# Layernormed causal cross-attention, residual and top-one mixture-of-experts layer

A Trainium2 kernel in raw Bass, and a series of changes to it. Each change is traced through the code, then its result is given.

The kernel walks over B batches, and each `iteration(b)` runs 64 score tiles while it prepares batch `b + 1` and finishes batch `b - 1` at fixed step numbers such as `AT_PROJ` and `AT_LOGITS`. The tensor engine transposes, projects and multiplies into three PSUM tensors: `scores_ps`, `attn_ps` and `misc_ps`. The scalar and vector engines empty those banks, and GpSimd normalises rows, scales V and scatters tokens into per-expert regions in DRAM. After the batches a routing plan is formed, and 128-row tiles are loaded, multiplied by their expert and stored to the output rows. All order between engines comes from semaphores, many of whose counts grow by batch, block or tile.

## The inputs

The reference program's inputs, by name, type and shape:

~~~text
x: float32 [8, 512, 256]
ctx_1024: float32 [8, 512, 256]
g_xattn: float32 [1]
g_ffn: float32 [1]
L0_xattn_w_q: float32 [256, 256]
L0_xattn_b_q: float32 [256]
L0_xattn_w_k: float32 [256, 256]
L0_xattn_b_k: float32 [256]
L0_xattn_w_v: float32 [256, 256]
L0_xattn_b_v: float32 [256]
L0_xattn_w_o: float32 [256, 256]
L0_xattn_b_o: float32 [256]
L0_ffn_gate_w: float32 [8, 256]
L0_ffn_expert_w: float32 [8, 256, 256]
~~~

## The kernel

This version passes the check below. Parts that the changes do not touch are left out, as marked.

~~~python
from contextlib import ExitStack
import concourse.bass as bass
from concourse import mybir
ALU = mybir.AluOpType
ACT = mybir.ActivationFunctionType
F32 = mybir.dt.float32
F32R = mybir.dt.float32r
BF16 = mybir.dt.bfloat16
I32 = mybir.dt.int32
U32 = mybir.dt.uint32
AX_X = mybir.AxisListType.X
P = 128
EPS = 1e-5
NEG = -1e30
def bank_uses(short, pairs, banks):
    use, at = [], 0
    for is_short in short:
        for g in range(pairs):
            use.append(at)
            at += 1 if not is_short or g % 2 else 0
    last = {u: n for n, u in enumerate(use)}
    before = [last[u - banks] if u >= banks else last[at + u - banks] - len(use) for u in use]
    assert at % banks == 0
    return [u % banks for u in use], before
def attention_moe_kernel(nc, x, ctx, g_xattn, g_ffn, w_q, b_q, w_k, b_k, w_v, b_v, w_o, b_o,
                         gate_w, expert_w, out):
    B, T, D = x.shape
    E = gate_w.shape[0]
    HD = 16
    KD = D // P
    TT = T // P
    NT = B * TT
    PAIRS = P // (2 * HD)
    KB = 64
    NKB = T // KB
    TILES = KD * NKB * PAIRS
    BLOCKS = KD * NKB
    BANKS = 4
    RING = 4
    LAG = 3
    SCALE = HD ** -0.5
    WEIGHT_DMAS = 4 + 2 * KD + 2 + 1 + 2
    STACK_DMAS = 2 * 2 * 4
    assert SCALE == 0.25 and KD == 2 and NKB == 8 and TT == 4 and E == 8 and B >= 3
    ROW = D + 4
    ID, MEAN, VAR, RSTD = D, D + 1, D + 2, D + 3
    REGION = B * T + P
    SLOTS = 8
    STEPS = -(-(NT + E) // SLOTS)
    ROUTE_STEPS = 6
    ROUTED = STEPS * SLOTS
    KEY_BLOCKS = 0, 7, 1, 6, 2, 5, 3, 4
    SHORT = [T - KB * kb <= T // 2 for _ in range(KD) for kb in KEY_BLOCKS]
    BANK_OF, READ_BEFORE = bank_uses(SHORT, PAIRS, BANKS)
    AT_CTX = 0, 1
    AT_PROJ = (7, 9), (12, 15), (33, 36), (43, 46)
    AT_XHAT = 28, 24
    AT_V = (49, 52), (57, 60)
    AT_Y = (17, 19), (20, 23)
    AT_X1T = 29, 31
    AT_GATE, AT_LOGITS, AT_RANK = 37, 43, 51
    AT_ATTN = 43, 11
    AT_X_STATS = 8, 13, 15, 19
    AT_X_VAR = 22, 25
    AT_X1_STATS = 25, 26, 27, 29
    AT_X1_VAR = 31, 32
    LO_LATER = 2
    AT_EXPERT = 22, 28, 33, 38, 44, 50, 55, 60
    EXPERT_BANK = 1, 0, 0, 0, 0, 1, 1, 1
    PROJ_BANK = 0, 1, 0, 0
    PROJ = ("k", 0), ("k", 1), ("q", 0), ("q", 1)
    def queries(kb):
        return T - KB * kb
    def natural(v):
        return v.rearrange("p (kb i) -> p kb i", i=KB)
    def split_order(v, j):
        if PROJ[j][0] == "k":
            return v.rearrange("p (i kb) -> p kb i", kb=NKB)
        return natural(v)
    with ExitStack() as es:
        def score_columns(n, width):
            half = T // 2 * (n % 2) if SHORT[n // PAIRS] else 0
            return scores_ps[:, BANK_OF[n], half:half + width]
        def sb(name, shape, dt=F32):
            return es.enter_context(nc.sbuf_tensor(name, shape, dt))
        def sem(name):
            return es.enter_context(nc.semaphore(name))
# ... lines 88 to 111 left out
        gates = sb("gates", [P, 2])
        identity = sb("identity", [P, P])
        identity_bf = sb("identity_bf", [P, P], BF16)
        causal_bf = sb("causal_bf", [P, KB], BF16)
        minus_half = sb("minus_half", [P, TT])
        stats = sb("stats", [P, TT, 6])
        mean_var = sb("mean_var", [P, TT, 2])
        var_eps = sb("var_eps", [P, TT])
        rstd = sb("rstd", [P, TT])
        ln_fence = sb("ln_fence", [P, 1])
        x1_bn = sb("x1_bn", [P, TT, 6])
        x1_eps = sb("x1_eps", [P, TT])
        gate_rows = sb("gate_rows", [E, D])
        gateT = sb("gateT", [P, KD, E])
        expert_rows = split[:].rearrange("p j h t -> p (j h t)").bitcast(F32).rearrange(
            "p (e d) -> p e d", d=D)
        expertT = sb("expertT", [P, KD, E, D])
        first_wins = sb("first_wins", [P, TT, E])
        x1_rows = sb("x1_rows", [P, TT, ROW])
        x1T = sb("x1T", [P, KD, T])
        gate_mean = sb("gate_mean", [E, 1])
        best = sb("best", [P, TT])
        ranked = sb("ranked", [P, TT, E])
# ... lines 135 to 144 left out
        ones_bf = sb("ones_bf", [P, P], BF16)
        padding = sb("padding", [P, ROW])
        thresholds = sb("thresholds", [1, E, NT])
        upto = sb("upto", [1, E, E])
        tile_no = sb("tile_no", [1, ROUTED, E])
        past = sb("past", [1, E, NT])
        tiles_of = sb("tiles_of", [1, E])
        tiles_upto = sb("tiles_upto", [1, E, E])
        ends = sb("ends", [1, E])
        shared = sb("shared", [E, 2 * ROUTED * E])
        logitsT = shared[:, 0:T]
        ended = shared[0:1, 0:ROUTED * E].rearrange("p (r e) -> p r e", e=E)
        ended_tiles = shared[0:1, ROUTED * E:].rearrange("p (r e) -> p r e", e=E)
        expert_f = sb("expert_f", [1, ROUTED])
        first_tile = sb("first_tile", [1, ROUTED])
        in_region = sb("in_region", [1, ROUTED])
        row_f = sb("row_f", [1, ROUTED])
        tile_expert = sb("tile_expert", [1, ROUTED], I32)
        tile_row = sb("tile_row", [1, ROUTED], I32)
        pad_row = sb("pad_row", [1, E], I32)
        rows_in = sb("rows_in", [P, SLOTS, ROW])
        v_flat = v_rows[:].rearrange("p a k g d -> p (a k g d)")
        h_rows = v_flat[:, 0:SLOTS * D].rearrange("p (s d) -> p s d", d=D)
        hT = v_flat[:, SLOTS * D:(SLOTS + 4) * D].rearrange("p (s k t) -> p s k t", s=4, k=KD)
        scores_ps = es.enter_context(nc.psum_tensor("scores_ps", [P, BANKS, T], F32))
        attn_ps = es.enter_context(nc.psum_tensor("attn_ps", [P, KD, T], F32))
        misc_ps = es.enter_context(nc.psum_tensor("misc_ps", [P, 2, T], F32))
        split_dram = nc.dram_tensor("split_dram", [B, 4, 2, P, T], F32, kind="Internal").ap()
        regions = nc.dram_tensor("regions", [E * REGION + P, ROW], F32, kind="Internal").ap()
# ... lines 174 to 255 left out
        def _(sp):
            def on_all(v):
                return v.rearrange("(a n) -> a n", a=1).partition_broadcast(P)
            def load_x(c):
                sp.dma_start(x_ring[:, bass.ds(TT * (c % 4), TT), :],
                             x_t[bass.ds(c, 1)].rearrange("a p t d -> (a p) t d")).then_inc(x_loaded, 16)
            def load_ctx(c):
                sp.dma_start(ctx_in[:], ctx_t[bass.ds(c, 1)].rearrange("a p t d -> (a p) t d"))\
                    .then_inc(ctx_loaded, 16)
            def store_split(c, j):
                sp.wait_ge(proj_lo[j], c + 1)
                sp.wait_ge(proj_hi[j], c + 1)
                sp.dma_start(split_dram[bass.ds(c, 1), j].rearrange("a h p t -> (a p) h t"),
                             split[:, j].bitcast(F32)).then_inc(split_stored[PROJ[j][1]], 16)
            def load_stack(c, h):
                for a, stack in enumerate((kstack[h], qstack[h])):
                    for head in range(2):
                        for prod in range(4):
                            part = prod % 2 if a == 0 else prod // 2
                            src = split_dram[bass.ds(c, 1), 2 * a + h, part].rearrange(
                                "a (g s d) t -> s (a d) g t", s=2, d=HD)[head]
                            row = 64 * head + HD * prod
                            dst = stack[row:row + HD, :, head, :] if a == 0 else stack[row:row + HD, :, :]
                            sp.dma_start(dst.bitcast(F32), src).then_inc(stack_loaded[h], 16)
# ... lines 280 to 335 left out
            def load_tile(i, s, first):
                at = sp.value_load(tile_row[0:1, bass.ds(SLOTS * i + s, 1)], min_val=0,
                                   max_val=E * REGION)
                if not first:
                    sp.wait_ge(row_stored[s], 16 * i)
                sp.dma_start(rows_in[:, s, :], regions[bass.ds(at, P), :]).then_inc(tile_loaded[s], 16)
# ... lines 342 to 349 left out
        def _(pool):
# ... lines 351 to 353 left out
            nc.gpsimd.memset(minus_half[:], -0.5).then_inc(consts_zeroed, 1)
            pool.wait_ge(consts_zeroed, 1)
            for m in (identity, identity_bf):
                nc.gpsimd.affine_select(out=m[:], in_=m[:], compare_op=ALU.not_equal, fill=1.0, base=0,
                                        pattern=[[-1, P]], channel_multiplier=1)
            for rows, base, done in ((P, KB, consts_zeroed), (KB, 0, consts_ready)):
# ... lines 360 to 362 left out
                last.then_inc(done, 1)
                pool.wait_ge(done, 2 if rows == P else 1)
            nc.gpsimd.iota(ids[:], pattern=[[P, NT]], base=0, channel_multiplier=1)
            for t in range(TT):
# ... lines 367 to 370 left out
            nc.gpsimd.iota(thresholds[:], pattern=[[0, E], [P, NT]], base=0, channel_multiplier=0,
                           allow_small_or_imprecise_dtypes=True)
            nc.gpsimd.iota(tile_no[:], pattern=[[1, ROUTED], [0, E]], base=0, channel_multiplier=0,
                           allow_small_or_imprecise_dtypes=True)
            nc.gpsimd.memset(padding[:], 0.0)
# ... lines 376 to 378 left out
            nc.gpsimd.memset(ones_bf[:], 1.0).then_inc(consts_zeroed, 1)
            pool.wait_ge(consts_zeroed, 3)
            nc.gpsimd.iota(padding[:, ID:ID + 1].bitcast(U32), pattern=[[0, 1]], base=B * T,
                           channel_multiplier=1).then_inc(padding_ready, 1)
            nc.gpsimd.affine_select(out=upto[:], in_=upto[:], compare_op=ALU.is_ge, fill=0.0, base=0,
                                    pattern=[[1, E], [-1, E]], channel_multiplier=0)
            nc.gpsimd.affine_select(out=earlier_bf[:], in_=earlier_bf[:], compare_op=ALU.is_gt, fill=0.0,
                                    base=0, pattern=[[1, P]], channel_multiplier=-1)\
                .then_inc(consts_ready, 1)
            pool.wait_ge(padding_ready, 1)
            pool.dma_start(regions[E * REGION:E * REGION + P, :], padding[:]).then_inc(regions_stored, 16)
            def rstd_of(c):
                pool.wait_ge(ln_var_eps, c + 1)
                nc.gpsimd.tensor_tensor(rstd[:], var_eps[:], minus_half[:], ALU.pow).then_inc(ln_rstd, 1)
            def x_row(c, t):
                return x_ring[:, bass.ds(TT * (c % 4) + t, 1), :].rearrange("p a d -> p (a d)")
            def centre(c, ts):
                if 0 in ts:
                    for k in range(KD):
                        pool.wait_ge(xhatT_filled[k], c)
                for t in ts:
                    last = nc.gpsimd.tensor_tensor(xhat[:, t, :], x_row(c, t),
                                                   mean_var[:, t, 0:1].to_broadcast([P, D]), ALU.subtract)
                if TT - 1 in ts:
                    last.then_inc(x_centred, 1)
            def normalise_x(c, ts):
                if 0 in ts:
                    pool.wait_ge(x_centred, c)
                    pool.wait_ge(ln_rstd, c + 1)
                for t in ts:
                    last = nc.gpsimd.tensor_tensor(xhat[:, t, :], xhat[:, t, :],
                                                   rstd[:, t:t + 1].to_broadcast([P, D]), ALU.mult)
                if TT - 1 in ts:
                    last.then_inc(xhat_ready, 1)
            def residual(c, ts):
                if 0 in ts:
                    pool.wait_ge(xhat_ready, c + 1)
                for t in ts:
                    last = nc.gpsimd.tensor_tensor(x_row(c, t), x_row(c, t), bo_all[:], ALU.add)
                if TT - 1 in ts:
                    last.then_inc(resid_ready, 1)
            def x1_rstd_of(c):
                pool.wait_ge(x1_var_eps, c + 1)
                nc.gpsimd.tensor_tensor(x1_rows[:, :, RSTD], x1_eps[:], minus_half[:], ALU.pow)\
                    .then_inc(x1_rstd, 1)
            def scatter(c, t):
                if t == 0:
                    pool.wait_ge(padding_ready, 1)
                    pool.wait_ge(dest_ready, c + 1)
                    pool.wait_ge(x1_rstd, c + 1)
                nc.gpsimd.indirect_dma_start(
                    regions[:, :], bass.IndirectOffsetOnAxis(ap=dest[:, t:t + 1], axis=0),
                    x1_rows[:, t, :], None).then_inc(regions_stored, 16)
            def scale_v(b, blk):
                if blk < 0:
                    b, blk = b - 1, blk + BLOCKS
                pool.wait_ge(zinv_done, BLOCKS * b + blk + 1)
                if not (isinstance(b, int) and BLOCKS * b + blk < RING):
                    pool.wait_ge(pv_done, BLOCKS * b + blk - RING + 1)
                if blk == 0:
                    pool.wait_ge(v_copied[0], b + 1)
                    pool.wait_ge(v_copied[1], b + 1)
                h, kb = blk // NKB, KEY_BLOCKS[blk % NKB]
                slot = blk % RING
# ... lines 443 to 447 left out
            def iteration(b, first=False, ln=True):
                for blk in range(BLOCKS):
# ... lines 450 to 462 left out
                    if blk in (14, 15) and not first:
                        for t in range(2):
                            scatter(b - 1, 2 * (blk - 14) + t)
            pool.wait_ge(wo_scaled, 1)
            rstd_of(0)
            rstd_of(1)
# ... lines 469 to 479 left out
            for t in range(TT):
                scatter(B - 1, t)
            def store_tile(count, s):
                pool.wait_ge(padding_ready, 1)
                pool.wait_ge(row_ready[s], count)
                nc.gpsimd.indirect_dma_start(
                    out_rows, bass.IndirectOffsetOnAxis(ap=rows_in[:, s, ID:ID + 1].bitcast(U32), axis=0),
                    rows_in[:, s, 0:D], None, bounds_check=last_id, oob_is_err=False)\
                    .then_inc(row_stored[s], 16)
            last_id = nc.gpsimd.to_reg(B * T - 1)
            with pool.Fori(1, STEPS + 1) as count:
                for s in range(SLOTS):
                    store_tile(count, s)
        @block.tensor
        def _(pe):
            def transposes(bank, source, k):
                for t in range(TT):
                    last = nc.tensor.transpose(bank[:, P * t:P * (t + 1)],
                                               source[:, t, P * k:P * (k + 1)], identity[:])
                return last
            def transpose_ctx(c, k):
                if k == 0:
                    pe.wait_ge(ctx_loaded, 16 * (c + 1))
                    if not (isinstance(c, int) and c < 2):
                        pe.wait_ge(seen_ready, c - 1)
                    elif c == 1:
                        pe.wait_ge(proj_lo[3], c)
                transposes(misc_ps[:, k], ctx_in, k).then_inc(ctxT_filled[k], 1)
            def transpose_xhat(c, k):
                pe.wait_ge(xhat_ready, c + 1)
                if k == 1 or isinstance(c, int) and c < 2:
                    pe.wait_ge(proj_lo[k], c + 1)
                else:
                    pe.wait_ge(y_added[1], c - 1)
                transposes(misc_ps[:, k], xhat, k).then_inc(xhatT_filled[k], 1)
            def project(c, j, k):
                a, m = PROJ[j]
                src, w = (ctxT, wk) if a == "k" else (xhatT, wq)
                if k == 0:
                    for i in range(KD):
                        pe.wait_ge(ctxT_copied[i] if a == "k" else xhatT_copied[i], c + 1)
                    if j == 3:
                        pe.wait_ge(proj_lo[2], c + 1)
                half = nc.tensor.matmul(misc_ps[:, PROJ_BANK[j], :], w[:, k, P * m:P * (m + 1)], src[:, k, :],
                                        start=(k == 0), stop=(k == KD - 1))
                if k == KD - 1:
                    half.then_inc(proj_filled[j], 1)
            def project_v(c, i, t):
                if t == 0:
                    if i == 1:
                        pe.wait_ge(v_copied[0], c + 1)
                    elif not (isinstance(c, int) and c == 0):
                        pe.wait_ge(attn_copied[0], c)
                cols = slice(P * (2 * i + t), P * (2 * i + t + 1))
                for k in range(KD):
                    last = nc.tensor.matmul(attn_ps[:, 0, D * t:D * (t + 1)], ctxT[:, k, cols],
                                            wv[:, k, :], start=(k == 0), stop=(k == KD - 1))
                if t == 1:
                    last.then_inc(v_filled[i], 1)
            def project_out(c, i, t, bank_free=None, count=0):
                if t == 0:
                    if i == 0:
                        for h in range(KD):
                            pe.wait_ge(attn_copied[h], c + 1)
                    else:
                        pe.wait_ge(bank_free, count)
                cols = slice(P * (2 * i + t), P * (2 * i + t + 1))
                for h in range(KD):
                    last = nc.tensor.matmul(y_banks[i][:, D * t:D * (t + 1)], attnT[:, h, cols],
                                            wo[:, h, :], start=(h == 0), stop=(h == KD - 1))
                if t == 1:
                    last.then_inc(y_filled[i], 1)
            def keys_of(h, g, kb):
                return kstack[h][:, g].rearrange("p s (i kb) -> p (s i) kb", kb=NKB)[:, :, kb]
            def transpose_x1(c, k, bank_free=None, count=0):
                for i in range(2):
                    pe.wait_ge(y_added[i], c + 1)
                if k == 1 and bank_free is not None:
                    pe.wait_ge(bank_free, count)
                transposes((attn_ps[:, 1], misc_ps[:, 1])[k], x1_rows, k).then_inc(x1T_filled[k], 1)
            def gate(c):
                for k in range(KD):
                    pe.wait_ge(x1T_copied[k], c + 1)
                for k in range(KD):
                    last = nc.tensor.matmul(attn_ps[0:E, 1, :], gateT[:, k, :], x1T[:, k, :],
                                            start=(k == 0), stop=(k == KD - 1))
                last.then_inc(logitsT_filled, 1)
            def logits(c, bank_free=None, count=0):
                pe.wait_ge(gateT_copied, 1)
                pe.wait_ge(logitsT_copied, c + 1)
                if bank_free is not None:
                    pe.wait_ge(bank_free, count)
                for t in range(TT):
                    last = nc.tensor.transpose(misc_ps[:, 1, E * t:E * (t + 1)],
                                               logitsT[:, P * t:P * (t + 1)], identity[0:E, 0:E])
                last.then_inc(logits_filled, 1)
            def ranks(c, bank_free, count):
                pe.wait_ge(bank_free, count)
                pe.wait_ge(onehot_ready, c + 1)
                pe.wait_ge(seen_ready, c + 1)
                out_all = misc_ps[:, 0, 0:TT * E]
                nc.tensor.matmul(out_all, earlier_bf[:], onehot[:].rearrange("p t e -> p (t e)"),
                                 start=True, stop=False)
                nc.tensor.matmul(out_all.rearrange("p (t e) -> p t e", t=TT), ones_bf[:],
                                 seen[:].unsqueeze(1).to_broadcast([P, TT, E]), start=False, stop=False)
                for t in range(TT - 1):
                    after = TT - 1 - t
                    last = nc.tensor.matmul(
                        misc_ps[:, 0, E * (t + 1):E * TT].rearrange("p (t e) -> p t e", t=after),
                        ones_bf[:], onehot[:, t:t + 1, :].to_broadcast([P, after, E]),
                        start=False, stop=(t == TT - 2))
                last.then_inc(rank_filled, 1)
            def transpose_expert(e):
                for k in range(KD):
                    for f in range(KD):
                        last = nc.tensor.transpose(
                            misc_ps[:, EXPERT_BANK[e], D * k + P * f:D * k + P * (f + 1)],
                            expert_rows[:, KD * e + f, P * k:P * (k + 1)], identity[:])
                last.then_inc(expertT_filled, 1)
            def score(b, n, first):
                blk, g = divmod(n, PAIRS)
                h, kb = blk // NKB, KEY_BLOCKS[blk % NKB]
                L = queries(kb)
# ... lines 603 to 621 left out
            def times_v(b, blk, first=False):
# ... lines 623 to 625 left out
                if kb == 0:
                    if h == 0:
                        pe.wait_ge(v_copied[1], b + 1)
                    elif not first:
                        pe.wait_ge(logitsT_copied, b)
                pe.wait_ge(v_scaled_done, BLOCKS * b + blk + 1)
                slot = blk % RING
# ... lines 633 to 702 left out
            for n in range(TILES):
                if n == 4:
                    pe.wait_ge(weights_in, 16 * WEIGHT_DMAS)
                    pe.wait_ge(wq_scaled, 2)
                    pe.wait_ge(gateT_copied, 1)
                prepare(0, n)
            pe.wait_ge(zeros_ready, 1)
# ... lines 710 to 727 left out
            def transpose_h(i, s):
                pe.wait_ge(h_ready[s], i + 1)
                for k in range(KD):
                    last = nc.tensor.transpose(hT_banks[s % 4][:, P * k:P * (k + 1)],
                                               h_rows[:, s, P * k:P * (k + 1)], identity[:])
                last.then_inc(hT_filled[s], 1)
            def times_expert(i, s, first):
                e = pe.value_load(tile_expert[0:1, bass.ds(SLOTS * i + s, 1)], min_val=0, max_val=E - 1)
                pe.wait_ge(hT_copied[s], i + 1)
                if s >= 4:
                    pe.wait_ge(expert_read[s - 4], i + 1)
                elif not first:
                    pe.wait_ge(expert_read[s + 4], i)
                for k in range(KD):
                    last = nc.tensor.matmul(expert_banks[s % 4], hT[:, s % 4, k, :],
                                            expertT[:, k, bass.ds(e, 1), :].rearrange("p a f -> p (a f)"),
                                            start=(k == 0), stop=(k == KD - 1))
                last.then_inc(expert_filled[s], 1)
            pe.wait_ge(plan_ready, 2)
            transpose_h(0, 0)
            def step(i, first=False, last=False):
                for s in range(SLOTS):
                    if s < SLOTS - 1:
                        transpose_h(i, s + 1)
                    elif not last:
                        transpose_h(i + 1, 0)
                    times_expert(i, s, first)
            step(0, first=True)
            with pe.Fori(1, STEPS - 1) as i:
                step(i)
            step(STEPS - 1, last=True)
        @block.scalar
        def _(act):
            act.wait_ge(gateT_filled, 1)
            nc.scalar.copy(gateT[:].rearrange("p k e -> p (k e)"), attn_ps[:, 0, 0:KD * E])\
                .then_inc(gateT_copied, 1)
            act.wait_ge(weights_in, 16 * WEIGHT_DMAS)
            nc.scalar.activation(gates[:], gates_in[:], ACT.Tanh).then_inc(gates_ready, 1)
            nc.scalar.mul(wq[:], wq[:], SCALE).then_inc(wq_scaled, 1)
            nc.scalar.mul(bq[:], bq[:], SCALE).then_inc(wq_scaled, 1)
            act.wait_ge(wq_scaled, 2)
            def copy(dst, src, filled, count, copied):
                act.wait_ge(filled, count)
                nc.scalar.copy(dst, src).then_inc(copied, 1)
            def split_hi(c, j):
                a, m = PROJ[j]
                act.wait_ge(proj_filled[j], c + 1)
                if not (isinstance(c, int) and c == 0):
                    act.wait_ge(split_stored[m], 32 * c)
                nc.scalar.activation(split_order(split[:, j, 0, :], j), natural(misc_ps[:, PROJ_BANK[j], :]),
                                     ACT.Identity,
                                     bias=(bk if a == "k" else bq)[:, m:m + 1]).then_inc(proj_hi[j], 1)
            def copy_attn(b, h):
                act.wait_ge(pv_done, BLOCKS * b + NKB * (h + 1))
                nc.scalar.copy(attnT[:, h, :], attn_ps[:, h, :]).then_inc(attn_copied[h], 1)
            def exps(b, n, first):
                blk, g = divmod(n, PAIRS)
                slot = blk % RING
                act.wait_ge(max_done, TILES * b + n + 1)
                if g == 0 and not (first and blk < RING):
                    act.wait_ge(pv_done, BLOCKS * b + blk - RING + 1)
                L = queries(KEY_BLOCKS[blk % NKB])
                nc.scalar.activation(probs[:, slot, g, 0:L], score_columns(n, L), ACT.Exp,
                                     bias=neg_max[:, slot, g:g + 1],
                                     accum_out=z_sum[:, slot, g:g + 1]).then_inc(exp_done, 1)
            def prepare(c, n):
                if n == AT_CTX[0]:
                    if not (isinstance(c, int) and c == 0):
                        act.wait_ge(v_filled[1], c)
                    copy(ctxT[:, 0, :], misc_ps[:, 0, :], ctxT_filled[0], c + 1, ctxT_copied[0])
                if n == AT_XHAT[0]:
                    if not (isinstance(c, int) and c == 0):
                        act.wait_ge(proj_filled[3], c)
                    copy(xhatT[:, 0, :], misc_ps[:, 0, :], xhatT_filled[0], c + 1, xhatT_copied[0])
                for j in range(4):
                    if n == AT_PROJ[j][1]:
                        split_hi(c, j)
            def copy_x1T(c, k):
                copy(x1T[:, k, :], (attn_ps[:, 1, :], misc_ps[:, 1, :])[k], x1T_filled[k], c + 1,
                     x1T_copied[k])
            def copy_logits(c):
                copy(logitsT, attn_ps[0:E, 1, :], logitsT_filled, c + 1, logitsT_copied)
            def copy_expert(e):
                act.wait_ge(expertT_filled, e + 1)
                nc.scalar.activation(expertT[:, :, e, :],
                                     misc_ps[:, EXPERT_BANK[e], :].rearrange("p (k f) -> p k f", k=KD), ACT.Copy,
                                     scale=gates[:, 1:2]).then_inc(expertT_copied, 1)
            def iteration(b, first=False, last=False):
                for n in range(TILES):
                    if not last:
                        prepare(b + 1, n)
# ... lines 819 to 824 left out
                    if n == AT_GATE and not first:
                        copy_logits(b - 1)
                    if n == AT_ATTN[0]:
                        copy_attn(b, 0)
                    exps(b, n, first)
            for n in range(TILES):
                prepare(0, n)
            iteration(0, first=True)
            with act.Fori(1, B - 1) as b:
                iteration(b)
            iteration(B - 1, last=True)
            copy_attn(B - 1, 1)
            for k in range(KD):
                copy_x1T(B - 1, k)
            copy_logits(B - 1)
            with act.Fori(0, STEPS) as i:
                for s in range(SLOTS):
                    copy(hT[:, s % 4].rearrange("p k t -> p (k t)"), hT_banks[s % 4], hT_filled[s], i + 1,
                         hT_copied[s])
        @block.vector
        def _(dve):
            for h in range(KD):
                nc.vector.memset(kstack[h][0:64, :, 1, :].bitcast(F32), 0.0)
                nc.vector.memset(kstack[h][64:128, :, 0, :].bitcast(F32), 0.0)
            nc.vector.memset(v_rows[:], 0.0).then_inc(zeros_ready, 1)
            dve.wait_ge(experts_in, 16)
            nc.vector.reduce_sum(gate_mean[:], gate_rows[:], AX_X).then_inc(gate_step, 1)
            dve.wait_ge(gate_step, 1)
            nc.vector.tensor_scalar(gate_mean[:], gate_mean[:], 1.0 / D, None, ALU.mult)\
                .then_inc(gate_step, 1)
            dve.wait_ge(gate_step, 2)
            nc.vector.tensor_scalar(gate_rows[:], gate_rows[:], gate_mean[:], None, ALU.subtract)\
                .then_inc(gate_centred, 1)
            dve.wait_ge(gates_ready, 1)
            nc.vector.tensor_scalar(wo[:], wo[:], gates[:, 0:1], None, ALU.mult)
            nc.vector.tensor_scalar(bo_all[:], bo_all[:], gates[:, 0:1], None, ALU.mult)\
                .then_inc(wo_scaled, 1)
            def tile_stats(c, t, row):
                nc.vector.bn_stats(stats[:, t, :], row)
            def split_lo(c, j):
                a, m = PROJ[j]
                dve.wait_ge(proj_hi[j], c + 1)
                nc.vector.scalar_tensor_tensor(
                    split_order(split[:, j, 1, :], j), natural(misc_ps[:, PROJ_BANK[j], :]),
                    (bk if a == "k" else bq)[:, m:m + 1],
                    split_order(split[:, j, 0, :], j).bitcast(F32), ALU.add, ALU.subtract).then_inc(proj_lo[j], 1)
            def copy_v(c, i, s):
                if s == 0:
                    dve.wait_ge(v_filled[i], c + 1)
                for head in range(2):
                    dst = v_rows[64 * head:64 * (head + 1), bass.ds(c % 2, 1),
                                 4 * i + s:4 * i + s + 3:2, :, HD * head:HD * (head + 1)]
                    src = attn_ps[64 * s:64 * (s + 1), 0, :].rearrange(
                        "p (t g s d) -> p s t g d", t=2, s=2, d=HD)[:, head]
                    bias = bv_all[64 * s:64 * (s + 1)].rearrange(
                        "p t (g s d) -> p s t g d", s=2, d=HD)[:, head]
                    last = nc.vector.tensor_tensor(dst.rearrange("p a t g d -> p (a t) g d"), src,
                                                   bias, ALU.add)
                if s == 1:
                    last.then_inc(v_copied[i], 1)
            def add_y(b, i):
                dve.wait_ge(y_filled[i], b + 1)
                if i == 0:
                    dve.wait_ge(resid_ready, b + 1)
                    dve.wait_ge(regions_stored, 16 * TT * b + 16)
                nc.vector.tensor_tensor(x1_rows[:, 2 * i:2 * i + 2, 0:D],
                                        y_banks[i].rearrange("p (t d) -> p t d", t=2),
                                        x_ring[:, bass.ds(TT * (b % 4) + 2 * i, 2), :], ALU.add)\
                    .then_inc(y_added[i], 1)
            def after(c, k):
                dve.wait_ge(route, ROUTE_STEPS * c + k)
            def finish(c, n):
                for i in range(2):
                    if n == AT_Y[i][1]:
                        add_y(c, i)
                if n in AT_X1_STATS:
                    t = AT_X1_STATS.index(n)
                    if t == 0:
                        dve.wait_ge(y_added[0], c + 1)
                        dve.wait_ge(y_added[1], c + 1)
                        nc.vector.tensor_copy(x1_rows[:, :, ID].bitcast(U32),
                                              ids[:, bass.ds(TT * c, TT)])
                    last = nc.vector.bn_stats(x1_bn[:, t, :], x1_rows[:, t, 0:D])
                    if t == TT - 1:
                        last.then_inc(x1_stats, 1)
                logits = misc_ps[:, 1, 0:TT * E].rearrange("p (t e) -> p t e", t=TT)
                rank = misc_ps[:, 0, 0:TT * E].rearrange("p (t e) -> p t e", t=TT)
                def over_experts(v):
                    return v.unsqueeze(2).to_broadcast([P, TT, E])
                if n == AT_X1_VAR[0]:
                    dve.wait_ge(x1_stats, c + 1)
                    nc.vector.memset(ln_fence[:], 0.0)
                    for t in range(TT):
                        last = nc.vector.bn_aggr(x1_rows[:, t, MEAN:VAR + 1], x1_bn[:, t, :])
                    last.then_inc(x1_mean_var, 1)
                if n == AT_X1_VAR[1]:
                    dve.wait_ge(x1_mean_var, c + 1)
                    nc.vector.tensor_scalar(x1_eps[:], x1_rows[:, :, VAR], EPS, None, ALU.add)\
                        .then_inc(x1_var_eps, 1)
                if n == AT_LOGITS:
                    dve.wait_ge(logits_filled, c + 1)
                    nc.vector.reduce_max(best[:], logits, AX_X).then_inc(route, 1)
                if n == AT_LOGITS + 1:
                    after(c, 1)
                    nc.vector.tensor_tensor(ranked[:], logits, over_experts(best[:]), ALU.is_equal)\
                        .then_inc(logits_read, 1)
                    dve.wait_ge(logits_read, c + 1)
# ... lines 932 to 958 left out
            def maxes(b, n, first):
                blk, g = divmod(n, PAIRS)
                L = queries(KEY_BLOCKS[blk % NKB])
                if not SHORT[blk]:
                    dve.wait_ge(scores_done, TILES * b + n + 1)
                    nc.vector.tensor_reduce(neg_max[:, blk % RING, g:g + 1], score_columns(n, L),
                                            AX_X, ALU.max, negate=True).then_inc(max_done, 1)
                elif n % 2 == 0:
                    dve.wait_ge(scores_done, TILES * b + n + 2)
                    both = scores_ps[:, BANK_OF[n], :].rearrange("p (a q) -> p a q", a=2)[:, :, 0:L]
                    nc.vector.tensor_reduce(neg_max[:, blk % RING, g:g + 2], both,
                                            AX_X, ALU.max, negate=True).then_inc(max_done, 2)
            def invert_z(b, blk):
                if blk < 0:
                    b, blk = b - 1, blk + BLOCKS
                dve.wait_ge(exp_done, TILES * b + PAIRS * (blk + 1))
                nc.vector.reciprocal(z_inv[:, blk % RING, :], z_sum[:, blk % RING, :])\
                    .then_inc(zinv_done, 1)
            def layernorm(c, n):
# ... lines 978 to 985 left out
                if n == AT_X_VAR[0]:
                    dve.wait_ge(ln_stats, c + 1)
                    if not (isinstance(c, int) and c == 0):
                        dve.wait_ge(xhat_ready, c)
                    nc.vector.memset(ln_fence[:], 0.0)
                    for t in range(TT):
# ... lines 992 to 997 left out
            def normalise_first():
                dve.wait_ge(ln_rstd, 1)
                for t in range(TT):
                    last = nc.vector.tensor_scalar(xhat[:, t, :], x_ring[:, t, :], mean_var[:, t, 0:1],
                                                   rstd[:, t:t + 1], ALU.subtract, ALU.mult)
                last.then_inc(xhat_ready, 1)
            def prepare(c, n):
                if n == AT_CTX[1]:
                    if not (isinstance(c, int) and c == 0):
                        dve.wait_ge(v_filled[1], c)
                    dve.wait_ge(ctxT_filled[1], c + 1)
                    nc.vector.tensor_copy(ctxT[:, 1, :], misc_ps[:, 1, :]).then_inc(ctxT_copied[1], 1)
                if n == AT_XHAT[1]:
                    dve.wait_ge(xhatT_filled[1], c + 1)
                    if not (isinstance(c, int) and c == 0):
                        dve.wait_ge(proj_filled[3], c)
                    nc.vector.tensor_copy(xhatT[:, 1, :], misc_ps[:, 1, :]).then_inc(xhatT_copied[1], 1)
                for j in range(4):
                    if n == AT_PROJ[j][1] + LO_LATER:
# ... lines 1017 to 1021 left out
            def iteration(b, first=False, ln=True, prep=True):
                for n in range(TILES):
                    if prep:
                        prepare(b + 1, n)
                    if not first:
                        finish(b - 1, n)
                    if ln:
                        layernorm(b + 2, n)
                    if n % PAIRS == 0 and not (first and n < 2 * PAIRS):
                        invert_z(b, n // PAIRS - 2)
                    maxes(b, n, first)
# ... lines 1033 to 1051 left out
            def then(instruction):
                steps[0] += 1
                instruction.then_inc(plan, 1)
                dve.wait_ge(plan, steps[0])
            def over_tiles(v):
                return v.unsqueeze(1).to_broadcast([1, ROUTED, E])
# ... lines 1058 to 1079 left out
            def normalise(i, s):
                dve.wait_ge(tile_loaded[s], 16 * (i + 1))
                nc.vector.tensor_scalar(h_rows[:, s, :], rows_in[:, s, 0:D], rows_in[:, s, MEAN:MEAN + 1],
                                        rows_in[:, s, RSTD:RSTD + 1], ALU.subtract, ALU.mult)\
                    .then_inc(h_ready[s], 1)
            def weigh(i, s):
                dve.wait_ge(expert_filled[s], i + 1)
                nc.vector.scalar_tensor_tensor(h_rows[:, s, :], h_rows[:, s, :], gates[:, 1:2],
                                               expert_banks[s % 4], ALU.mult, ALU.add)\
                    .then_inc(expert_read[s], 1)
            def add_rows(i, s):
                dve.wait_ge(expert_read[s], i + 1)
                nc.vector.tensor_tensor(rows_in[:, s, 0:D], rows_in[:, s, 0:D], h_rows[:, s, :], ALU.add)\
                    .then_inc(row_ready[s], 1)
            def step(i, last=False):
                for s in range(SLOTS):
                    weigh(i, s)
                    if s < SLOTS - 3:
                        normalise(i, s + 3)
                    elif not last:
                        normalise(i + 1, s + 3 - SLOTS)
                    add_rows(i, s)
# ... lines 1102 to 1106 left out
_INS = ["x", "ctx_1024", "g_xattn", "g_ffn", "L0_xattn_w_q", "L0_xattn_b_q", "L0_xattn_w_k",
        "L0_xattn_b_k", "L0_xattn_w_v", "L0_xattn_b_v", "L0_xattn_w_o", "L0_xattn_b_o",
        "L0_ffn_gate_w", "L0_ffn_expert_w"]
def kernel(**inputs):
# ... lines 1111 to 1116 left out
    for name in _INS:
        a = _np.ascontiguousarray(inputs[name])
        arrays[f"in_{name}"] = a
        args.append(nc.dram_tensor(f"in_{name}", a.shape, _mybir.dt.from_np(a.dtype),
                                   kind="ExternalInput").ap())
    shape = tuple(inputs["x"].shape)
    args.append(nc.dram_tensor("out_x", shape, _mybir.dt.float32, kind="ExternalOutput").ap())
# ... lines 1124 to 1127 left out
~~~

## The check

Each version is built for the chip and then run in the instruction-level simulator with its race detector on. The run must end, and the outputs must be finite and agree with the reference within bounds. A version can fail by a data race (a PSUM bank conflict among them), a semaphore race, a deadlock, NaN or inf, wrong values, a read of memory that it has not written, or a refusal by the build. The simulator fills memory that was never written with NaN and refuses most reads of bytes that still belong to an earlier tile.

## Change 1, to the kernel above

~~~diff
--- before.py
+++ after.py
@@ -836,7 +836,6 @@
             copy_attn(B - 1, 1)
             for k in range(KD):
                 copy_x1T(B - 1, k)
-            copy_logits(B - 1)
             with act.Fori(0, STEPS) as i:
                 for s in range(SLOTS):
                     copy(hT[:, s % 4].rearrange("p k t -> p (k t)"), hT_banks[s % 4], hT_filled[s], i + 1,
@@ -865,7 +864,7 @@
                 a, m = PROJ[j]
                 dve.wait_ge(proj_hi[j], c + 1)
                 nc.vector.scalar_tensor_tensor(
-                    split_order(split[:, j, 1, :], j), natural(misc_ps[:, PROJ_BANK[j], :]),
+                    split_order(split[:, j, 1, :], j), natural(misc_ps[:, m, :]),
                     (bk if a == "k" else bq)[:, m:m + 1],
                     split_order(split[:, j, 0, :], j).bitcast(F32), ALU.add, ALU.subtract).then_inc(proj_lo[j], 1)
             def copy_v(c, i, s):
@@ -888,7 +887,7 @@
                     dve.wait_ge(resid_ready, b + 1)
                     dve.wait_ge(regions_stored, 16 * TT * b + 16)
                 nc.vector.tensor_tensor(x1_rows[:, 2 * i:2 * i + 2, 0:D],
-                                        y_banks[i].rearrange("p (t d) -> p t d", t=2),
+                                        attn_ps[:, 1, :].rearrange("p (t d) -> p t d", t=2),
                                         x_ring[:, bass.ds(TT * (b % 4) + 2 * i, 2), :], ALU.add)\
                     .then_inc(y_added[i], 1)
             def after(c, k):
@@ -907,7 +906,7 @@
                     last = nc.vector.bn_stats(x1_bn[:, t, :], x1_rows[:, t, 0:D])
                     if t == TT - 1:
                         last.then_inc(x1_stats, 1)
-                logits = misc_ps[:, 1, 0:TT * E].rearrange("p (t e) -> p t e", t=TT)
+                logits = misc_ps[:, 0, 0:TT * E].rearrange("p (t e) -> p t e", t=TT)
                 rank = misc_ps[:, 0, 0:TT * E].rearrange("p (t e) -> p t e", t=TT)
                 def over_experts(v):
                     return v.unsqueeze(2).to_broadcast([P, TT, E])
~~~

The change drops the final `copy_logits(B - 1)` and alters the PSUM bank read by `split_lo`, by `add_y` and by the `logits` view in `finish`. Two things are to be checked: whether `logitsT_copied` still reaches the count that `logits` awaits for the last batch, and whether each altered read names the bank that `project`, `project_out` or `logits` filled.

`copy_logits(b - 1)` runs in `iteration(b)` for `b` from 1 to `B - 1`, so `logitsT_copied` is raised B - 1 times. `logits(B - 1)` waits for `c + 1`, which is B, and would park the tensor engine. That point lies behind the batch loops, and trip `b` of 1 meets another fault first.

`PROJ_BANK` is 0, 1, 0, 0 while `m` runs 0, 1, 0, 1, so `split_lo(c, 3)` takes bank 1 for bank 0. `add_y` takes `attn_ps[:, 1, :]` for both `i`. These alter numbers, which are compared only after the run.

`logits` writes `misc_ps[:, 1, ...]`, yet the view reads `misc_ps[:, 0]`. At `AT_LOGITS`, 43, `reduce_max` waits for `logits_filled`, which covers matmuls up to those transposes. `project(b + 1, 3, k)`, with `AT_PROJ[3]` of (43, 46), writes bank 0 behind them. It waits for `xhatT_copied` and for `proj_lo[2]`, due at step 36 + 2. Nothing orders this write against the read; the Trainium skill's PSUM page calls two engines in one bank and quadrant a collision.

Verdict: it fails with a data race.

Result: the version failed with a data race.

~~~text
PsumBankConflict: PSUM bank conflict (core 0): DVE READ(misc_ps) and the earlier PE WRITE(misc_ps) both use PSUM bank 6, partitions 0-31, and nothing orders them: the earlier instruction is PE instruction #397 and engine DVE is only synchronized with PE instructions through #396. Two engines may not access one 2048-byte PSUM bank within the same 32-partition quadrant at the same time, reads included and whether or not their bytes overlap (here partitions 0-127 on PE and 0-127 on DVE): the bank is one single-ported RAM per partition and the hardware does not arbitrate. On trn2 the NEFF runs to completion and NRT reports TRAINIUM_NC_ERROR_TYPE_PSUM_COLLISION (NRT_EXEC_COMPLETED_WITH_ERR, code 1004), a colliding read can return corrupted data and a colliding Activation or DVE write is mostly dropped; measured for every pairing of a PE write, an Activation read or write and a DVE read or write in one block, clean across quadrants and across banks. Order the two with a semaphore wait, or put them on different banks. (neuron-cc's scheduler fences such pairs, in a pass concourse does not run; Tile serializes the accesses to each PSUM bank.)
[cut]
~~~

## Change 2, to the kernel above

~~~diff
--- before.py
+++ after.py
@@ -565,7 +565,6 @@
                                             start=(k == 0), stop=(k == KD - 1))
                 last.then_inc(logitsT_filled, 1)
             def logits(c, bank_free=None, count=0):
-                pe.wait_ge(gateT_copied, 1)
                 pe.wait_ge(logitsT_copied, c + 1)
                 if bank_free is not None:
                     pe.wait_ge(bank_free, count)
~~~

The change removes the wait on `gateT_copied` from `logits`, leaving the wait on `logitsT_copied` and the optional `bank_free` wait. Two things are to be checked: whether every `gate` matmul that reads `gateT` is ordered after the scalar engine's copy by another wait, and whether `logitsT_copied` and `bank_free` cover everything that the transposes in `logits` read and overwrite.

The scalar engine's first instruction copies `attn_ps[:, 0, 0:KD * E]` into `gateT` and raises `gateT_copied` to 1. The tensor engine waits for that count at `n == 4` of its prologue. `gate(c)` also waits for both `x1T_copied[k]` to reach `c + 1`, and `copy_x1T` raises them from the same scalar queue, a strict FIFO by the Trainium skill's PSUM page. Every `gate` matmul therefore follows the `gateT` copy without the removed line.

The transposes in `logits` read `logitsT` and `identity[0:E, 0:E]`, not `gateT`, and overwrite columns 0 to 31 of `misc_ps[:, 1]`. `copy_logits` writes `logitsT` after `logitsT_filled`, which the last matmul of `gate(c)` raises, and then raises `logitsT_copied` to `c + 1`. That bank held half 1 of `x1T`; `copy_x1T(c, 1)` reads it out and raises `x1T_copied[1]`, for which `gate(c)` has already waited. The `bank_free` wait is untouched. The removed wait compared with 1 in every batch, so it tracked no batch's buffer, and both reads and overwrite stay ordered.

Verdict: it passes the check.

Result: the version passed the check.

## Change 3, to the kernel above

~~~diff
--- before.py
+++ after.py
@@ -394,8 +394,7 @@
                 return x_ring[:, bass.ds(TT * (c % 4) + t, 1), :].rearrange("p a d -> p (a d)")
             def centre(c, ts):
                 if 0 in ts:
-                    for k in range(KD):
-                        pool.wait_ge(xhatT_filled[k], c)
+                    pool.wait_ge(xhatT_filled[1], c)
                 for t in ts:
                     last = nc.gpsimd.tensor_tensor(xhat[:, t, :], x_row(c, t),
                                                    mean_var[:, t, 0:1].to_broadcast([P, D]), ALU.subtract)
~~~

The change makes `centre` wait on `xhatT_filled[1]` alone, where it waited on both `xhatT_filled` semaphores before overwriting `xhat`. Two things are to be checked: whether `transpose_xhat` with `k` of 0 has finished reading `xhat` whenever `xhatT_filled[1]` reaches `c`, and whether the later writes of `xhat` in `normalise_x` are likewise ordered after both transposes.

`transposes(misc_ps[:, k], xhat, k).then_inc(xhatT_filled[k], 1)` raises one semaphore per half, on that half's fourth transpose. The step table takes half 1 first: `AT_XHAT = 28, 24` has the vector engine copy half 1 at step 24 and the scalar engine copy half 0 at step 28. In the loop, half 0 is also held for `y_added[1]`, raised at step 23. The Trainium skill's TensorE page says that matmuls complete in program order, so `xhatT_filled[1]` covers nothing issued behind half 1.

Take `centre(2, ts)`. Its wait passes at a count of 2, when `transpose_xhat(1, 1)` is complete. `transpose_xhat(1, 0)`, queued behind, reads columns 0 to 127 of `xhat`, while the GpSimd subtract writes all 256 columns of `xhat[:, 0, :]`. No wait orders that write after that read.

`normalise_x` waits for `x_centred` and `ln_rstd`, both raised by GpSimd, and names no transpose of its own. The unordered subtract in `centre` is enough: half 0 can be turned from the next batch's rows.

Verdict: it fails with a data race.

Result: the version failed with a data race.

~~~text
RaceCondition: Single-core race (core 0)
WRITE(xhat) without proper synchronization with prior op READ(xhat) which is PE instruction #120, but this WRITE is only synchronized with PE instructions through #112.
Prior Instruction I-1606 :  PE Matmult wait:S[proj_lo_k0]>=2 out=[dt.float32@misc_ps_set:[[1024, 128], [1, 128]]] in=[dt.float32@identity_set:[[128, 128], [1, 128]], dt.float32@xhat_set:[[1024, 128], [1, 128]]] start_tensor_calc=True stop_tensor_calc=True is_transpose=True tile_size=(128, 128) tile_position=(0, 0) 
Current Instruction I-876 :  PL TensorTensor wait:S[xhatT_filled1]>=2 out=[dt.float32@xhat_set:[[1024, 128], [1, 256]]] in=[dt.float32@x_ring_set+2048:[[4096, 128], [1, 256]], dt.float32@mean_var_set:[[8, 128], [0, 256]]] op=AluOpType.subtract 
~~~
